# A change to a kernel

A Trainium2 kernel in raw Bass. Each change is traced through the code before it is run; then its result is given, and at the end why.

## The inputs

The reference program's inputs, by name, type and shape:

~~~text
L0_attn_u: float32 [4, 1024, 256]
L0_attn_in_w: float32 [256, 768]
L0_attn_in_b: float32 [768]
L0_attn_short_w: float32 [768, 3]
L0_attn_short_b: float32 [768]
L0_attn_mlp_w1: float32 [3, 64]
L0_attn_mlp_b1: float32 [64]
L0_attn_mlp_w2: float32 [64, 64]
L0_attn_mlp_b2: float32 [64]
L0_attn_mlp_w3: float32 [64, 64]
L0_attn_mlp_b3: float32 [64]
L0_attn_mlp_wo: float32 [64, 256]
L0_attn_freq: float32 [1, 64]
L0_attn_filt_bias: float32 [256]
L0_attn_out_w: float32 [256, 256]
L0_attn_out_b: float32 [256]
L0_ffn_w1: float32 [1024, 256]
L0_ffn_b1: float32 [1024]
L0_ffn_w2: float32 [256, 1024]
L0_ffn_b2: float32 [256]
L0_c: float32 [4, 256]
L0_wmod: float32 [256, 1536]
L1_attn_Wq: float32 [256, 1024]
L1_attn_Wk: float32 [256, 256]
L1_attn_Wv: float32 [256, 256]
L1_attn_Wo: float32 [1024, 256]
L1_ffn_Wr: float32 [256, 8]
L1_ffn_br: float32 [8]
L1_ffn_W1: float32 [8, 256, 256]
L1_ffn_b1: float32 [8, 256]
L1_ffn_W2: float32 [8, 256, 256]
L1_ffn_b2: float32 [8, 256]
L1_c: float32 [4, 256]
L1_wmod: float32 [256, 1536]
~~~

## The kernel

This version passes the check below. Parts that the changes do not touch are left out, as marked.

~~~python
from contextlib import ExitStack
import numpy as np
import concourse.bass as bass
from concourse import mybir
F32 = mybir.dt.float32
F32R = mybir.dt.float32r
U32 = mybir.dt.uint32
ALU = mybir.AluOpType
ACT = mybir.ActivationFunctionType
AX = mybir.AxisListType.X
P = 128
B, L, D = 4, 1024, 256
NT = L // P
ND = D // P
HALF = 512
NHALF = L // HALF
EPS = 1e-5
S = 256
NB = L // S
ST = S // P
FILT = 64
EMB = 3
INNER = 3 * D
# ... lines 24 to 26 left out
HID = 1024
NH1 = HID // P
HEADS, KV, HD = 16, 4, 64
GQ = HEADS // KV
QCOL, KCOL, VCOL = 0, HEADS * HD, (HEADS + KV) * HD
QKV = (HEADS + 2 * KV) * HD
# ... lines 33 to 57 left out
    return [(w, i) for w, i in rows if w < HEADS]
EXPERTS, TOPK = 8, 2
# ... lines 60 to 66 stand in the diff
        "mod_picked": 2, "conv_done": 6, "vx_done": 2, "y_dve": 7, "prod_done": 3, "re_read": 1, "yv_done": 4,
        "var_done": 8, "hrow_done": 32, "h_lo_done": 16, "g_lo_done": 16, "rope_a": 20, "rope_done_dve": 2,
        "rope_lo": 10, "nm_done": 16, "low_dve": 80, "inverse_done": 16, "oT_done": 16, "top_done": 1,
        "w1_split": 2, "x_done": 1, "tap_made": 1, "edge_done": 6, "gates_mixed": 1, "bias_added": 6, "y_pool": 3,
        "rstd_done": 8, "causal_made": 1, "rope_done": 8, "v_done": 4, "low_pool": 112, "x_loaded": 16,
        "gates_loaded": 16, "first_rows0": 64, "first_cols": 64, "first_rows1": 64, "m_loaded0": 128,
        "q_loaded2": 160, "k_loaded1": 96, "m_loaded1": 128, "rope_stored0": 48, "q2_loaded0": 112,
# ... lines 74 to 79 stand in the diff
ROUND = float(1.5 * 2 ** 23)
def shape_constants():
# ... lines 82 to 99 left out
    rope = np.tile(np.stack([cos.T, sin.T], axis=1), (P // (HD // 2), 1, 1))
    c = lambda a: np.ascontiguousarray(a, dtype=np.float32)
    return {"fwd": c(fwd), "inv": c(inv), "zT": c(z.T), "decay": c(decay), "rope": c(rope)}
def adaln_hyena_binffn_gqa_moe(nc, d, out, gate_scratch, kf_scratch, q_scratch, k_scratch, inverse_scratch, scratch):
    es = ExitStack()
    with es:
        def sb(name, shape, dt=F32, stack=es):
            return stack.enter_context(nc.sbuf_tensor(name, shape, dt))
        def sem(name):
            return es.enter_context(nc.semaphore(name))
# ... lines 110 to 112 left out
        wqkv = sb("wqkv", [P, 2, ND, QKV], F32R)
        wo = sb("wo", [P, HEADS * HD // P, D])
        rope = sb("rope", [P, 2, L])
        mrow = sb("mrow", [P, L])
        wr = sb("wr", [P, 2, ND, EXPERTS], F32R)
# ... lines 118 to 125 left out
        alpha1 = sb("alpha1", [P, NH1])
        rows = sb("rows", [P, 2, D])
        alpha2 = sb("alpha2", [P, D])
        modT = sb("modT", [P, 2, 4, ND, B])
# ... lines 130 to 146 left out
        zT = tmp[0:EMB, :, :, :].rearrange("p a b n -> p (a b n)")
        gabs, gsgn = hfull[0:B, 0, :], hfull[0:B, 1, :]
        with ExitStack() as a:
            in_w = sb("in_w", [P, 2, ND, INNER], F32R, a)
            sgn1 = sb("sgn1", [P, ND, HID], F32R, a)
# ... lines 152 to 154 left out
            with ExitStack() as ak:
                inv = sb("inv", [P, 3 * ST, S], F32, ak)
                Kf = sb("Kf", [P, NB, 3, ST * D], F32, ak)
                with ExitStack() as a0:
                    fwd_old = sb("fwd_old", [P, ST, 2 * S], F32, a0)
                    kern = sb("kern", [P, NT, D], F32, a0)
                    decay = sb("decay", [P, NT, D], F32, a0)
                    w2T = sb("w2T", [P, NH1, D], F32, a0)
                    fw1 = sb("fw1", [EMB, FILT], F32, a0)
                    fw23 = sb("fw23", [FILT, 2, FILT], F32, a0)
                    fwo = sb("fwo", [FILT, D], F32, a0)
                    fb = sb("fb", [FILT, 4], F32, a0)
                    ang = sb("ang", [FILT, L], F32, a0)
                    sine = sb("sine", [FILT, L], F32, a0)
                    wr_raw = sb("wr_raw", [P, ND, EXPERTS], F32, a0)
                    cT = sb("cT", [P, 2, ND, B], F32, a0)
                    grow = sb("grow", [B, 2, 2 * D], F32, a0)
                    ones = sb("ones", [P, P], F32, a0)
                with ExitStack() as a1:
# ... lines 174 to 176 left out
                    vrow = sb("vrow", [P, NT, D], F32, a1)
# ... lines 178 to 183 stand in the diff
                    (1, 3): three(spare[:, 3 * ST * D:]), (2, 2): work[:, 0:3, :]}
# ... lines 185 to 237 left out
        def stored_at(k):
            if k in (0, 2):
                return k_scratch[:, :, k // 2 * HALF:(k // 2 + 1) * HALF]
# ... lines 241 to 256 stand in the diff
                 "m_loaded1", "v_copied",
# ... lines 258 to 261 left out
        for n in names:
# ... lines 263 to 274 stand in the diff
            return at(f"q_loaded{u % QRING}", 32 * (u // QRING + (u % QRING > 0)))
# ... lines 276 to 298 left out
        class Banks:
            def __init__(self):
                self.reset()
            def reset(self):
                self.low, self.batch = 0, 0
                self.at, self.uses, self.frees, self.owner, self.chunk = 0, [0] * 8, [0] * 8, [None] * 8, {}
            def take(self, pe, key, n=1, until=None, at=None, counted=True):
                if at is None:
                    while self.at % n:
                        self.at += 1
                    b = self.low + self.at % (8 - self.low)
                    self.at += n
                else:
                    b = at
                for q in range(b, b + n):
                    if self.owner[q] is not None:
                        pe.wait_ge(*self.owner[q])
                self.uses[b] += counted
                if until is None:
                    self.frees[b] += 1
                    until = (freed[b], self.frees[b])
                for q in range(b, b + n):
                    self.owner[q] = until
                self.chunk[self.batch, key] = (b, self.uses[b])
                return b
            def held(self, key):
                return self.chunk[self.batch, key][0]
            def wait(self, eng, key):
# ... lines 327 to 346 stand in the diff
                for n, (a, c, q) in enumerate(pairs):
                    i = mm(o, lhs(a, q), rhs(c, q), start=n == 0, stop=n == len(pairs) - 1)
                return i
            def sign_mm(o, lhs, rhs, pairs):
# ... lines 351 to 398 stand in the diff
                        if m:
                            terms_ += [(fwd, ST * (m - 1) + q, q) for q in range(ST)]
                        for n, (tab, t, q) in enumerate(terms_):
# ... lines 402 to 416 stand in the diff
                            pe.wait_ge(*at("hrow_done", k * NT + t + 1))
                        i = tr(ps[:, b, u * P:(u + 1) * P], hrow[:, t, dt * P:(dt + 1) * P], ident[:, :])
# ... lines 419 to 426 stand in the diff
                for e in range(2):
                    b = bk.take(pe, ("rope", k, e), until=at("rope_a", 2 * k + e + 1))
                    h, c = k % 2 if k >= 4 else k // 2, col + e * P
                    split_mm(ps[:, b, :], lambda a, q: wqkv[:, a, q, c:c + P],
                             lambda a, q: hT[:, a, q, h * HALF:(h + 1) * HALF], ND).then_inc(ready[b], 1)
# ... lines 432 to 477 left out
            def values(u, c, j):
                g, n = u // GQ, NBLK * u + 4 * c + j
                lo, hi = max(c * HALF, j * P), (c + 1) * HALF
                if j == 0:
                    bk.take(pe, ("pv", u, c), until=at("o_done", NHALF * u + c + 1), at=c, counted=False)
                    if u == c == 0:
                        pe.wait_ge(*at("v_done", NT // 2))
                pe.wait_ge(*at("exp_done", n + 1))
                o = ps[0:HD + 1, c, lo - c * HALF:HALF]
                high, low = psplit[:, n % PRING, 0, 0:hi - lo], psplit[:, n % PRING, 1, 0:hi - lo]
                mm(o, vhi[:, g, j, :], high, start=j == 0, stop=False)
                mm(o, vlo[:, g, j, :], high, start=False, stop=False)
                pe.wait_ge(*low_made(n))
                mm(o, vhi[:, g, j, :], low, start=False, stop=j == 4 * c + 3).then_inc(s["pv_done"], 1)
# ... lines 492 to 504 left out
            def spectra(j):
                pe.wait_ge(*at("vrow_done", NHALF * (ND - 1) + j // 2 + 1))
                b = bk.take(pe, ("vf", j), 3, at=VBANK[j],
                            until=spectrum_read(j))
# ... lines 509 to 532 left out
            def long_out(h):
                pe.wait_ge(*at("yv_done", ND * (h + 1)))
                for t in range(4 * h, 4 * h + 4, 2):
# ... lines 536 to 540 left out
                    i.then_inc(ready[b], 1)
            def route():
                h_ready(LN_MOE, 0)
                b = bk.take(pe, ("router",))
                split_mm(ps[0:1, b, 0:EXPERTS], lambda a, q: hT[:, a, q, 0:1], lambda a, q: wr[:, a, q, :], ND)\
# ... lines 546 to 553 stand in the diff
                        gated_rows(0)
# ... lines 555 to 613 left out
                for n in range(NBLK - LAG, NBLK):
                    values(HEADS - 1, *BLOCKS[n])
                def attended(t, u, b, some):
                    for q in some:
# ... lines 618 to 623 stand in the diff
                    for u in range(2):
                        attended(t, u, b, range(HEADS // 2 - 1))
                pe.wait_ge(*at("oT_done", HEADS))
                for t, b in first:
                    attended(t, 0, b, (HEADS // 2 - 1,))
                    attended(t, 1, b, (HEADS // 2 - 1,)).then_inc(ready[b], 1)
# ... lines 630 to 640 left out
                for k in range(TOPK):
                    pe.wait_ge(*at("w1_split", k + 1))
                    for h in range(NHALF):
                        if k == 0 and h:
                            h_ready(LN_MOE, h)
                        for n in range(ND):
                            b = bk.take(pe, ("moe1", k, h, n), until=at("egelu_done", (k * NHALF + h) * ND + n + 1))
                            split_mm(ps[:, b, :], lambda a, q: w1s[:, k, a, q, n * P:(n + 1) * P],
                                     lambda a, q: hT[:, a, q, h * HALF:(h + 1) * HALF], ND).then_inc(ready[b], 1)
# ... lines 650 to 652 left out
                for t in range(0, NT, 2):
                    b = bk.take(pe, ("moe2", t))
                    pe.wait_ge(*at("egelu_done", ND * NHALF + ND * (t // 4 + 1)))
                    for u in range(2):
                        for n in range(TOPK * ND):
                            i = mm(ps[:, b, u * D:(u + 1) * D], geT[:, n, (t + u) * P:(t + u + 1) * P],
                                   w2e[:, n // ND, n % ND, :], start=n == 0, stop=n == TOPK * ND - 1)
# ... lines 660 to 684 stand in the diff
                    b = bk.wait(act, ("ln", k, h, dt))
                    if n >= 2:
                        act.wait_ge(*at("h_lo_done", n - 1))
                    args = {"bias": mod[:, 0, dt:dt + 1], "scale": mod[:, 1, dt:dt + 1]}
# ... lines 689 to 699 stand in the diff
                    act.wait_ge(*at("rest_stored1", 16 * 2))
# ... lines 701 to 706 left out
                A(split_of(k)[:, 0], turned(k)[:, 0:2, :], ACT.Copy).then_inc(s["rope_hi"], 1)
            def turn_maxima(u):
                b = bk.wait(act, ("nm", u))
# ... lines 710 to 757 left out
            for bi in range(B):
                begin(bi)
                act.wait_ge(*at("tap_made", 1))
                for n, e in enumerate(E_ORDER):
# ... lines 762 to 765 left out
                    dst = tapped(e)
# ... lines 767 to 820 left out
                for k in range(TOPK):
                    act.wait_ge(*at(f"expert_loaded{k}", 16 * 3))
                    for h in range(NHALF):
                        for n in range(ND):
                            b = bk.wait(act, ("moe1", k, h, n))
                            A(geT[:, k * ND + n, h * HALF:(h + 1) * HALF], ps[:, b, :], ACT.Gelu,
                              bias=b1e[:, k, n:n + 1]).then_inc(s["egelu_done"], 1)
                if bi + 1 < B:
                    for h in range(NHALF):
# ... lines 830 to 838 stand in the diff
                    .then_inc(freed[b], 1)
# ... lines 840 to 847 stand in the diff
                V.tensor_scalar(gsgn, grow[:, layer, :], 0.0, 2.0, ALU.is_ge, ALU.mult)
                dve.drain()
                V.tensor_scalar(gabs, gabs, 0.25, None, ALU.max)
                V.tensor_scalar(gsgn, gsgn, -1.0, None, ALU.add)
# ... lines 852 to 859 stand in the diff
                    b = bk.wait(dve, ("filter", layer, h))
                    V.tensor_scalar(ang[:, h * HALF:(h + 1) * HALF], ps[0:FILT, b, :], fb[:, layer:layer + 1],
                                    fb[:, 3:4], ALU.add, ALU.mult).then_inc(freed[b], 1)
# ... lines 863 to 867 left out
                V.scalar_tensor_tensor(out=ang[:, :], in0=turn[:, :], scalar=-TWO_PI_HI, in1=ang[:, :],
                                       op0=ALU.mult, op1=ALU.add)
                dve.drain()
                V.scalar_tensor_tensor(out=ang[:, :], in0=turn[:, :], scalar=-TWO_PI_LO, in1=ang[:, :],
                                       op0=ALU.mult, op1=ALU.add)
# ... lines 873 to 895 stand in the diff
            def normed(k, h, src):
# ... lines 897 to 901 left out
                V.tensor_scalar(var[:, four], mv[:, four, 1], EPS, None, ALU.add).then_inc(s["var_done"], 1)
                dve.wait_ge(*at("rstd_done", k * NHALF + h + 1))
                for t in range(4 * h, 4 * h + 4):
                    V.tensor_scalar(hrow[:, t, :], src[:, t, :], mv[:, t, 0:1], rstd[:, t:t + 1],
                                    ALU.subtract, ALU.mult).then_inc(s["hrow_done"], 1)
            def h_low(k, h):
                for dt in range(ND):
                    n = (k * NHALF + h) * ND + dt
                    cols = slice(h * HALF, (h + 1) * HALF)
                    dve.wait_ge(*at("hT_done", n + 1))
                    V.tensor_tensor(hT[:, 1, dt, cols], hfull[:, n % 2, :], hT[:, 0, dt, cols].bitcast(F32),
                                    ALU.subtract).then_inc(s["h_lo_done"], 1)
            def split(dst, src, done=None):
                V.tensor_copy(dst[0], src)
                dve.drain()
                i = V.tensor_tensor(dst[1], src, dst[0].bitcast(F32), ALU.subtract)
                if done is not None:
                    i.then_inc(done, 1)
            def pick_first(bi):
# ... lines 921 to 941 stand in the diff
                for t in tiles or range(4 * h, 4 * h + 4, 2):
                    b = bk.wait(dve, (name, t))
                    r = (t // 2) % 2
                    V.tensor_tensor(tmp[:, r, :, :], ps[:, b, :].rearrange("p (t n) -> p t n", t=2),
                                    gate.unsqueeze(1).broadcast_to([P, 2, D]), ALU.mult).then_inc(freed[b], 1)
# ... lines 947 to 962 left out
                V.tensor_tensor(r[:, 1, :], r[:, 1, :], r[:, 2, :], ALU.add).then_inc(s["rope_done_dve"], 1)
# ... lines 964 to 987 left out
            def scale(u):
# ... lines 989 to 1010 left out
            for bi in range(B):
# ... lines 1012 to 1015 left out
                for n, e in enumerate(E_ORDER):
                    dst = tapped(e)
                    b = bk.wait(dve, ("up", n, 1)) - 1
# ... lines 1019 to 1024 left out
                    V.scalar_tensor_tensor(out=dst[:, 2:L], in0=u[:, 0:L - 2], scalar=short_w[:, e, 0:1],
                                           in1=dst[:, 2:L], op0=ALU.mult, op1=ALU.add).then_inc(s["conv_done"], 1)
                    if n == 3:
                        dve.drain()
                        dve.wait_ge(*at("vx_done", 1))
                        V.tensor_tensor(vx[:, 1, :], vx[:, 1, :], x1[:, :], ALU.mult).then_inc(s["vx_done"], 1)
                for i in range(NB):
                    multiply(0, i, Yf[i]).then_inc(s["y_dve"], 1)
                for i in range(1, NB):
                    multiply(1, i, made[1, i]).then_inc(s["prod_done"], 1)
                dve.wait_ge(*at("y_pool", 1))
# ... lines 1036 to 1040 left out
                V.tensor_tensor(Yf[2], Yf[2], made[2, 2], ALU.add).then_inc(s["y_dve"], 1)
                multiply(3, 3, spectrum(3))
                dve.wait_ge(*at("y_pool", 3))
                V.tensor_tensor(Yf[3], Yf[3], spectrum(2), ALU.add).then_inc(s["y_dve"], 1)
                dve.drain()
                V.tensor_tensor(Yf[3], Yf[3], spectrum(3), ALU.add).then_inc(s["y_dve"], 1)
# ... lines 1047 to 1053 left out
                for h in range(NHALF):
                    for n in range(NH1):
# ... lines 1056 to 1063 left out
                        V.tensor_tensor(gT[:, 1, n, cols], gfull[:, m % 4, :], gT[:, 0, n, cols].bitcast(F32),
                                        ALU.subtract).then_inc(s["g_lo_done"], 1)
                add_to_x("ffn2", 0, escale[:, 0, :], bias=2)
                normed(LN_ATT, 0, x)
                add_to_x("ffn2", 1, escale[:, 0, :], bias=2, tiles=(4,))
# ... lines 1069 to 1074 stand in the diff
                turn_and_add(1)
                low(0)
# ... lines 1077 to 1123 left out
                if bi + 1 < B:
                    pick_first(bi + 1)
                    dve.wait_ge(*at("x_next_loaded", 16))
                    dve.wait_ge(*at("hT_done", (LN_MOE + 1) * NHALF * ND))
# ... lines 1128 to 1132 left out
                for h in range(NHALF):
                    add_to_x("moe2", h, escale[:, 1, :], bias=3, norm_follows=False)
# ... lines 1135 to 1141 stand in the diff
            G.memset(mrow[:, :], 0.0)
            G.memset(neghalf[:, :], -0.5)
# ... lines 1144 to 1148 left out
            pool.drain().then_inc(s["const_made"], 1)
            def normed(k, h):
                four = slice(4 * h, 4 * h + 4)
                pool.wait_ge(*at("var_done", k * NHALF + h + 1))
                G.tensor_tensor(rstd[:, four], var[:, four], neghalf[:, four], ALU.pow).then_inc(s["rstd_done"], 1)
# ... lines 1154 to 1161 left out
            G.tensor_tensor(tap_b[:, :], tap_b[:, :], edge[:, :, 0], ALU.add)
            pool.drain()
            G.tensor_scalar(edge[:, :, :], edge[:, :, :], -1.0, 0.0, ALU.mult, ALU.add)
# ... lines 1165 to 1171 stand in the diff
                                        terms[:, n, :].unsqueeze(1).broadcast_to([P, 2, D]), ALU.add)
                q.then_inc(s["bias_added"], 1)
            def normed_then_bias(k, h, n):
                normed(k, h)
                pool.wait_ge(*at("hrow_done", k * NT + 4 * h + 4))
# ... lines 1177 to 1188 left out
                G.tensor_tensor(r[:, 1, :], r[:, 1, :], r[:, 2, :], ALU.add).then_inc(s["rope_done"], 1)
# ... lines 1190 to 1196 left out
            for bi in range(B):
# ... lines 1198 to 1254 left out
                pool.wait_ge(*at("hrow_done", LN_MOE * NT + NT))
                for h in range(NHALF):
# ... lines 1257 to 1316 stand in the diff
                    sp.wait_ge(*at("rope_lo", k + 1))
                    dma(stored_at(k), flat_split(k)).then_inc(rope_stored(k)[0], 16)
                def load_key(g, cols, done):
                    one = k_scratch[g * 32:(g + 1) * 32, :, cols]
                    dma(khl[0:HD, g % 2, cols].bitcast(F32), one[:, 0:2]).then_inc(done, 16)
                    dma(khl[HD:P, g % 2, cols].bitcast(F32), one[:, 2:4]).then_inc(done, 16)
                    dma(k2[0:HD, g % 2, cols].bitcast(F32), one[:, 0:2]).then_inc(done, 16)
# ... lines 1324 to 1387 left out
                sp.wait_ge(*at("top_done", 1))
                chosen = [bass.ds(nc.sync.value_load(topi[0:1, k:k + 1], min_val=0, max_val=EXPERTS - 1), 1)
                          for k in range(TOPK)]
                for k, one in enumerate(chosen):
                    dma(w1e[:, k, :, :], d["W1"][one].rearrange("e p q n -> p (e q) n")).then_inc(s[f"w1_loaded{k}"], 16)
                for k, one in enumerate(chosen):
                    for dst, src in ((w2e[:, k, :, :], d["W2"][one].rearrange("e p q n -> p (e q) n")),
                                     (b1e[:, k, :], d["b1"][one].rearrange("e p q -> p (e q)")),
                                     (b2e[:, k, :], d["b2"][one, :].broadcast_to([P, D]))):
                        dma(dst, src, allow_slow_non_contiguous=True).then_inc(s[f"expert_loaded{k}"], 16)
# ... lines 1398 to 1404 stand in the diff
                                     + [(Kf[:, :, :, :].rearrange("p m k n -> p (m k n)"), kf_scratch),
                                        (out_w[:, :, :], d["out_w"]), (fwd[:, :, :], d["fwd"][:, 0]),
                                        (inv[:, :, :], d["inv"])]):
                        dma(dst, src).then_inc(s["l0_loaded"], 16)
                    sp.wait_ge(*at("l0_loaded", 16 * 7))
                sp.wait_ge(*at("x_done", 1))
                dma(out[bi:bi + 1, :, :].rearrange("a (t p) n -> p (a t) n", p=P), x[:, :, :])\
                    .then_inc(stored, 16)
            sp.wait_ge(stored, 16 * B)
# ... lines 1414 to 1423 left out
    o["L0_ffn_w1"] = tiles(g["L0_ffn_w1"], NH1)
    o["w1T"] = tiles(np.ascontiguousarray(g["L0_ffn_w1"].T), ND)
    o["w2T"] = tiles(np.ascontiguousarray(g["L0_ffn_w2"].T), NH1)
    o["in_w"] = tiles(g["L0_attn_in_w"], ND)
    o["out_w"] = tiles(g["L0_attn_out_w"], ND)
    o["wo"] = tiles(g["L1_attn_Wo"], HEADS * HD // P)
    o["wr"] = tiles(g["L1_ffn_Wr"], ND)
# ... lines 1431 to 1441 left out
    o["wqkv"] = tiles(np.concatenate([q, k, g["L1_attn_Wv"]], axis=1), ND)
# ... lines 1443 to 1447 left out
    o["wmod0"] = tiles(g["L0_wmod"], ND)
    o["wmod1"] = tiles(g["L1_wmod"], ND)
    return o
def kernel(**inputs):
# ... lines 1452 to 1459 left out
    gate_scratch = nc.dram_tensor("gate_scratch", (B, 4 * D), F32, kind="Internal").ap()
# ... lines 1461 to 1469 left out
~~~

## The check

Each version is built for the chip and then run in the instruction-level simulator with its race detector on. The run must end, and the outputs must be finite and agree with the reference within bounds. A version can fail by a data race, a semaphore race, a deadlock, NaN or inf, wrong values, a read of memory that it has not written, or a refusal by the build. The simulator fills memory that was never written with NaN and refuses most reads of bytes that still belong to an earlier tile. The race detector takes semaphore waits and drains, with what follows from them, as order. Queue order serves between TensorE's matmuls and transposes, except in the row-tile case below; on another engine it does not order a compute instruction's write after an earlier compute instruction's read, whatever the distance. It also counts as data races, when nothing orders them, two engines on one PSUM bank and 32-partition quadrant, reads included; two matmuls from different row tiles of one tiling mode into one bank and quadrant; and two Pool instructions in which different Q7 cores both read or both write the same 16 partitions, the cores being counted from each operand's start partition. A wait on an engine's compute instruction covers its earlier compute instructions. Most reads of SBUF or PSUM bytes last written under another tensor's name are refused, padding included.

## Change 1, to the kernel above

~~~diff
--- before.py
+++ after.py
@@ -60,7 +60,7 @@
 E_ORDER = (4, 2, 5, 3, 0, 1)
 VBANK = (0, 3, 0, 3)
 LN_FFN, LN_ATT, LN_MOE, LN_NEXT = range(4)
-NLOADED = 16
+NLOADED = 11
 EACH = {"re_done": 4, "pv_done": 192, "tap_done": 12, "vrow_done": 4, "re_copied": 4, "hT_done": 16,
         "gelu_done": 16, "rope_hi": 10, "v_copied": 4, "rest_stored0": 32, "next_loaded": 48, "rest_stored1": 32,
         "q_loaded1": 160, "q2_loaded1": 128, "nmr_done": 16, "exp_done": 192, "o_done": 32, "egelu_done": 8,
@@ -74,6 +74,8 @@
         "q_loaded0": 160, "sum_loaded": 256, "inverse_stored": 256, "inverse_loaded": 256, "rope_stored1": 48,
         "k_loaded0": 48, "w1_loaded0": 16, "w1_loaded1": 16, "expert_loaded0": 48, "expert_loaded1": 48,
         "x_next_loaded": 16, "l0_loaded": 112}
+SETUP = -1
+MADE = {"mod_picked": 1, "var_done": 2, "rstd_done": 2, "hrow_done": 8, "hT_done": 4, "h_lo_done": 4}
 PI_DOWN = 3.1415925
 TWO_PI_HI = 6.28125
 TWO_PI_LO = float(2 * np.pi - 6.28125)
@@ -178,6 +180,10 @@
                     Ya = sb("Ya", [P, NB - 1, 3, ST * D], F32, a1)
             turn, w1rows = sine, hrow
             wraw = spare[:, 0:ND * 6 * D].rearrange("p (q n) -> p q n", q=ND)
+            wmod = [wraw, Kf[:, 0:2, :, :].rearrange("p m k n -> p m (k n)")]
+            in_raw = Kf[:, 3, :, :].rearrange("p k n -> p (k n)").rearrange("p (q n) -> p q n", q=ND)
+            qkv_raw = [wo[:, :, :].rearrange("p q n -> p (q n)")[:, 0:QKV],
+                       rope[:, :, :].rearrange("p c n -> p (c n)")[:, 0:QKV]]
             three = lambda flat: flat[:, 0:3 * ST * D].rearrange("p (k n) -> p k n", k=3)
             Yf = [Ya[:, i, :, :] for i in range(NB - 1)] + [three(spare[:, :])]
             made = {(1, 1): work[:, 0:3, :], (1, 2): three(hrow[:, :, :].rearrange("p t n -> p (t n)")),
@@ -241,16 +247,14 @@
             h, g = (k // 2, 0) if k < 4 else (k % 2, k // 2 - 1)
             return q_scratch[g % 2, :, :, h * HALF:(h + 1) * HALF]
         ps = es.enter_context(nc.psum_tensor("ps", [P, 8, HALF], F32))
-        bar = sem("bar")
-        go = {e: sem("go_" + e) for e in ("tensor", "vector", "scalar", "gpsimd")}
         weights_stored = sem("weights_stored")
         stored = sem("stored")
-        names = ["loaded", "loaded_filter", "loaded_c", "loaded_windows", "const_made", "filter_angle",
+        names = ["loaded", "loaded_filter", "loaded_layers", "loaded_c", "loaded_windows", "loaded_mod0", "loaded_mod1", "loaded_in", "loaded_qkv", "loaded_w1", "loaded_w2", "loaded_rows", "const_made", "filter_angle",
                  "filter_sine", "kern_done", "kf_copied", "kf_mixed", "re_done", "re_copied", "re_read", "abs_done", "silu_done", "gate_rows", "gate_stored",
                  "mod_picked", "x_loaded", "x_next_loaded", "gates_loaded", "gates_mixed", "var_done",
                  "rstd_done", "hrow_done", "hT_done", "bias_added", "tap_made", "tap_done", "edge_done", "conv_done", "vx_done",
                  "vrow_done", "prod_done", "y_dve", "y_pool", "yv_done", "gelu_done", "g_lo_done", "h_lo_done",
-                 "w1_split", "sgn_done", "raw_used", "loaded_raw", "l0_loaded", "rope_a", "rope_done", "rope_done_dve", "rope_hi",
+                 "w1_split", "sgn_done", "raw_used", "qkv_split", "loaded_late", "l0_loaded", "rope_a", "rope_done", "rope_done_dve", "rope_hi",
                  "rope_lo", "rest_stored0", "rest_stored1", "rope_stored0", "rope_stored1", "first_rows0", "first_rows1", "first_cols", "next_loaded",
                  "q_loaded0",
                  "q_loaded1", "q_loaded2", "q2_loaded0", "q2_loaded1", "k_loaded0", "k_loaded1", "v_done", "nm_done", "nmr_done", "m_loaded0",
@@ -263,12 +267,11 @@
             s[n] = sem(n)
         ready = [sem(f"ready{i}") for i in range(8)]
         freed = [sem(f"freed{i}") for i in range(8)]
-        cleared = list(s.values()) + ready + freed
-        nums = [q.num for q in cleared]
-        assert nums == list(range(nums[0], nums[0] + len(nums)))
-        now = {"batch": 0}
+        now = {"batch": SETUP}
         def at(name, n):
-            return s[name], n + now["batch"] * EACH.get(name, 0)
+            if now["batch"] == SETUP:
+                return s[name], n
+            return s[name], n + MADE.get(name, 0) + now["batch"] * EACH.get(name, 0)
         def m_loaded(u):
             return at(f"m_loaded{u % 2}", 16 * (u // 2 + 1))
         def q_loaded(u):
@@ -327,20 +330,16 @@
                 b, use = self.chunk[self.batch, key]
                 eng.wait_ge(ready[b], use)
                 return b
-        banks = {"setup": Banks(), "batch": Banks()}
+        bk = Banks()
         def begin(bi):
-            now["batch"] = banks["batch"].batch = bi
-            banks["batch"].at = 0
-        def part_ends(eng, name):
-            eng.drain().then_inc(bar, 1)
-            eng.wait_ge(go[name], 1)
-            eng.sem_clear(go[name])
+            now["batch"] = bk.batch = bi
+            bk.at = 0
         def tapped(e):
             return {0: x0[:, e % ND, :], 1: x1[:, :], 2: vx[:, e % ND, :]}[e // ND]
         block = es.enter_context(nc.Block())
         @block.tensor
         def _(pe):
-            begin(0)
+            begin(SETUP)
             mm, tr = nc.tensor.matmul, nc.tensor.transpose
             def split_mm(o, lhs, rhs, tiles):
                 pairs = [(a, c, q) for q in range(tiles) for a, c in ((0, 0), (0, 1), (1, 0))]
@@ -351,48 +350,43 @@
                 for n, (a, q) in enumerate(pairs):
                     i = mm(o, lhs(a, q), rhs(a, q), start=n == 0, stop=n == len(pairs) - 1)
                 return i
-            def modulation(layer):
-                pe.wait_ge(*at("silu_done", 1))
-                pe.wait_ge(*at("loaded_raw", 16 * (layer + 1)))
-                b = bk.take(pe, ("modT", layer))
-                for n, kind in enumerate((0, 1, 3, 4)):
+            MOD_BANK, GATE_BANK = (2, 5), (3, 4)
+            KINDS = (0, 1, 3, 4)
+            def modulation(layer, some):
+                if some[0] == 0:
+                    pe.wait_ge(*at("silu_done", 1))
+                    pe.wait_ge(*at(f"loaded_mod{layer}", 16))
+                    bk.take(pe, ("modT", layer), at=MOD_BANK[layer])
+                b = bk.held(("modT", layer))
+                for n in some:
                     for dt in range(ND):
                         o = (n * ND + dt) * B
                         for q in range(ND):
-                            i = mm(ps[:, b, o:o + B], wraw[:, q, kind * D + dt * P:kind * D + (dt + 1) * P],
+                            i = mm(ps[:, b, o:o + B], wmod[layer][:, q, KINDS[n] * D + dt * P:KINDS[n] * D + (dt + 1) * P],
                                    cT[:, layer, q, :], start=q == 0, stop=q == ND - 1)
-                i.then_inc(ready[b], 1)
-                b = bk.take(pe, ("gate", layer))
+                if some[-1] == 3:
+                    i.then_inc(ready[b], 1)
+            def gate(layer):
+                b = bk.take(pe, ("gate", layer), at=GATE_BANK[layer])
                 for n, kind in enumerate((2, 5)):
                     for q in range(ND):
                         i = mm(ps[0:B, b, n * D:(n + 1) * D], cT[:, layer, q, :],
-                               wraw[:, q, kind * D:(kind + 1) * D], start=q == 0, stop=q == ND - 1)
+                               wmod[layer][:, q, kind * D:(kind + 1) * D], start=q == 0, stop=q == ND - 1)
                 i.then_inc(ready[b], 1)
-            bk = banks["setup"]
-            pe.wait_ge(*at("loaded_filter", 16 * 9))
-            for layer in range(3):
+            def filtered(layer):
+                pe.wait_ge(*at("loaded_layers", 16 * 5) if layer else at("loaded_filter", 16 * 4))
                 if layer:
                     pe.wait_ge(*at("filter_sine", layer))
                 for h in range(NHALF):
-                    b = bk.take(pe, ("filter", layer, h))
+                    b = bk.take(pe, ("filter", layer, h), at=h)
                     w = fw1[:, :] if layer == 0 else fw23[:, layer - 1, :]
                     src = zT if layer == 0 else sine
                     mm(ps[0:FILT, b, :], w, src[:, h * HALF:(h + 1) * HALF], start=True, stop=True)\
                         .then_inc(ready[b], 1)
-                if layer != 1:
-                    modulation(layer // 2)
-            pe.wait_ge(*at("filter_sine", 3))
-            for t in range(0, NT, 2):
-                b = bk.take(pe, ("kern", t), until=at("kern_done", t // 2 + 1))
-                for u in range(2):
-                    i = mm(ps[:, b, u * D:(u + 1) * D], sine[:, (t + u) * P:(t + u + 1) * P], fwo[:, :],
-                           start=True, stop=True)
-                i.then_inc(ready[b], 1)
-            pe.wait_ge(*at("loaded_windows", 16 * 3))
-            pe.wait_ge(*at("kern_done", NT // 2))
-            for m in range(NB):
+            def kernel_spectrum(m):
                 for c in range(2):
-                    b = bk.take(pe, ("kf", m, c), until=(s[("kf_copied", "kf_mixed")[c]], m + 1))
+                    b = bk.take(pe, ("kf", m, c), until=at(("kf_copied", "kf_mixed")[c], m + 1),
+                                at=(6 + 2 * m + c) % 8)
                     for ft in range(ST):
                         col = (c * ST + ft) * P
                         terms_ = [(fwd_old, ST * m + q, q) for q in range(ST)]
@@ -402,15 +396,34 @@
                             i = mm(ps[:, b, ft * D:(ft + 1) * D], tab[:, q, col:col + P], kern[:, t, :],
                                    start=n == 0, stop=n == len(terms_) - 1)
                     i.then_inc(ready[b], 1)
+            filtered(0)
+            modulation(0, (0, 1, 2))
+            filtered(1)
+            modulation(0, (3,))
+            gate(0)
             pe.wait_ge(*at("const_made", 1))
             pe.wait_ge(*at("abs_done", 1))
-            b = bk.take(pe, ("alpha2",))
+            b = bk.take(pe, ("alpha2",), at=GATE_BANK[1])
             for q in range(NH1):
                 i = mm(ps[:, b, 0:D], ones[:, :], w2T[:, q, :], start=q == 0, stop=q == NH1 - 1)
             i.then_inc(ready[b], 1)
+            filtered(2)
+            modulation(1, (0, 1, 2, 3))
+            pe.wait_ge(*at("filter_sine", 3))
+            for t in range(0, NT, 2):
+                b = bk.take(pe, ("kern", t), until=at("kern_done", t // 2 + 1), at=(6, 7, 0, 1)[t // 2])
+                for u in range(2):
+                    i = mm(ps[:, b, u * D:(u + 1) * D], sine[:, (t + u) * P:(t + u + 1) * P], fwo[:, :],
+                           start=True, stop=True)
+                i.then_inc(ready[b], 1)
+            gate(1)
+            pe.wait_ge(*at("loaded_windows", 16 * 3))
+            pe.wait_ge(*at("kern_done", NT // 2))
+            kernel_spectrum(0)
             def normed(k, h):
                 for dt in range(ND):
-                    b = bk.take(pe, ("ln", k, h, dt), until=at("hT_done", (k * NHALF + h) * ND + dt + 1))
+                    b = bk.take(pe, ("ln", k, h, dt), until=at("hT_done", (k * NHALF + h) * ND + dt + 1),
+                                at=(2, 3, 5, 4)[2 * h + dt] if now["batch"] == SETUP else None)
                     for u in range(4):
                         t = 4 * h + u
                         if dt == 0:
@@ -419,8 +432,8 @@
                     i.then_inc(ready[b], 1)
             for h in range(NHALF):
                 normed(0, h)
-            part_ends(pe, "tensor")
-            bk = banks["batch"]
+            for m in range(1, NB):
+                kernel_spectrum(m)
             def h_ready(k, h):
                 pe.wait_ge(*at("h_lo_done", (k * NHALF + h + 1) * ND))
             def project(k, col):
@@ -546,8 +559,8 @@
                     .then_inc(ready[b], 1)
             for bi in range(B):
                 begin(bi)
+                pe.wait_ge(*at("h_lo_done", 0))
                 if bi:
-                    pe.wait_ge(*at("h_lo_done", 0))
                     pe.wait_ge(*at("l0_loaded", 0))
                 for n, e in enumerate(E_ORDER):
                     if n == 4:
@@ -618,6 +631,7 @@
                         i = mm(ps[:, b, u * D:(u + 1) * D], oT[:, q, (t + u) * P:(t + u + 1) * P], wo[:, q, :],
                                start=q == 0 and (u == 0 or t >= 4), stop=q == HEADS // 2 - 1 and (u == 1 or t >= 4))
                     return i
+                pe.wait_ge(*at("loaded_late", 16 * 2))
                 pe.wait_ge(*at("oT_done", HEADS - 2))
                 first = [(t, bk.take(pe, ("out1", t))) for t in (0, 2)]
                 for t, b in first:
@@ -660,25 +674,34 @@
                     i.then_inc(ready[b], 1)
         @block.scalar
         def _(act):
-            begin(0)
+            begin(SETUP)
             A = nc.scalar.activation
-            bk = banks["setup"]
+            load = nc.scalar.dma_start
+            load(cT[:, :, :, :], d["cT"], allow_slow_non_contiguous=True).then_inc(s["loaded_c"], 16)
+            load(wmod[0], d["wmod0"]).then_inc(s["loaded_mod0"], 16)
+            load(w2T[:, :, :], d["w2T"]).then_inc(s["loaded_w2"], 16)
+            load(wmod[1], d["wmod1"]).then_inc(s["loaded_mod1"], 16)
+            load(in_raw, d["in_w"]).then_inc(s["loaded_in"], 16)
             act.wait_ge(*at("loaded_c", 16))
             A(cT[:, :, :, :], cT[:, :, :, :], ACT.Silu).then_inc(s["silu_done"], 1)
-            for layer in range(3):
+            def sines(layer):
                 act.wait_ge(*at("filter_angle", layer + 1))
                 A(sine[:, :], ang[:, :], ACT.Sin).then_inc(s["filter_sine"], 1)
-            act.wait_ge(*at("loaded", 16 * NLOADED))
-            A(sgn1[:, :, :], x[:, :, :].rearrange("p t n -> p (t n)").rearrange("p (q n) -> p q n", q=ND), ACT.Sign)\
-                .then_inc(s["sgn_done"], 1)
+            sines(0)
+            act.wait_ge(*at("loaded_w2", 16))
             A(sgn2[:, :, :], w2T[:, :, :], ACT.Sign).then_inc(s["sgn_done"], 1)
             act.drain()
             A(w2T[:, :, :], w2T[:, :, :], ACT.Abs).then_inc(s["abs_done"], 1)
-            for m in range(NB):
+            sines(1)
+            act.wait_ge(*at("loaded_w1", 16))
+            A(sgn1[:, :, :], x[:, :, :].rearrange("p t n -> p (t n)").rearrange("p (q n) -> p q n", q=ND), ACT.Sign)\
+                .then_inc(s["sgn_done"], 1)
+            sines(2)
+            b = bk.wait(act, ("alpha2",))
+            A(alpha2[:, :], ps[:, b, 0:D], ACT.Copy, scale=1.0 / HID).then_inc(freed[b], 1)
+            def copy_spectrum(m):
                 b = bk.wait(act, ("kf", m, 0))
                 A(Kf[:, m, 2, :], ps[:, b, :], ACT.Copy).then_inc(s["kf_copied"], 1)
-            b = bk.wait(act, ("alpha2",))
-            A(alpha2[:, :], ps[:, b, 0:D], ACT.Copy, scale=1.0 / HID).then_inc(freed[b], 1)
             def normed(k, h, mod):
                 for dt in range(ND):
                     n = (k * NHALF + h) * ND + dt
@@ -689,11 +712,12 @@
                     A(hfull[:, n % 2, :], ps[:, b, :], ACT.Identity, **args)
                     A(hT[:, 0, dt, h * HALF:(h + 1) * HALF], ps[:, b, :], ACT.Identity, **args)\
                         .then_inc(s["hT_done"], 1)
+            copy_spectrum(0)
             act.wait_ge(*at("mod_picked", 1))
             for h in range(NHALF):
                 normed(0, h, modn)
-            part_ends(act, "scalar")
-            bk = banks["batch"]
+            for m in range(1, NB):
+                copy_spectrum(m)
             def high(k):
                 act.wait_ge(*rope_sum(k))
                 if k == 4:
@@ -830,9 +854,8 @@
                         normed(LN_NEXT, h, modn)
         @block.vector
         def _(dve):
-            begin(0)
+            begin(SETUP)
             V = nc.vector
-            bk = banks["setup"]
             def modulation(layer):
                 b = bk.wait(dve, ("modT", layer))
                 V.tensor_copy(modT[:, layer, :, :, :].rearrange("p k t b -> p (k t b)"), ps[:, b, 0:4 * ND * B])\
@@ -840,8 +863,10 @@
                 dve.drain()
                 for k in (1, 3):
                     V.tensor_scalar(modT[:, layer, k, :, :], modT[:, layer, k, :, :], 1.0, None, ALU.add)
+            def copy_gate(layer):
                 b = bk.wait(dve, ("gate", layer))
                 V.tensor_copy(grow[:, layer, :], ps[0:B, b, :]).then_inc(freed[b], 1)
+            def bound_gate(layer):
                 dve.drain()
                 V.scalar_tensor_tensor(out=gabs, in0=grow[:, layer, :], scalar=-1.0, in1=grow[:, layer, :],
                                        op0=ALU.mult, op1=ALU.max)
@@ -852,8 +877,8 @@
                 dve.drain()
                 V.tensor_tensor(grow[:, layer, :], gabs, gsgn, ALU.mult).then_inc(s["gate_rows"], 1)
                 dve.drain()
-            dve.wait_ge(*at("loaded_filter", 16 * 9))
-            for layer in range(3):
+            def angles(layer):
+                dve.wait_ge(*at("loaded_layers", 16 * 5) if layer else at("loaded_filter", 16 * 4))
                 if layer:
                     dve.wait_ge(*at("filter_sine", layer))
                 for h in range(NHALF):
@@ -873,23 +898,26 @@
                 dve.drain()
                 V.tensor_scalar(ang[:, :], ang[:, :], PI_DOWN, -PI_DOWN, ALU.min, ALU.max)\
                     .then_inc(s["filter_angle"], 1)
-                if layer == 0:
-                    modulation(0)
+            def mix_spectrum(m):
+                b = bk.wait(dve, ("kf", m, 1))
+                dve.wait_ge(*at("kf_copied", m + 1))
+                V.tensor_tensor(Kf[:, m, 0, :], ps[:, b, :], Kf[:, m, 2, :], ALU.subtract)
+                V.tensor_tensor(Kf[:, m, 1, :], ps[:, b, :], Kf[:, m, 2, :], ALU.add).then_inc(s["kf_mixed"], 1)
+            angles(0)
+            angles(1)
+            modulation(0)
+            angles(2)
+            copy_gate(0)
+            dve.wait_ge(*at("loaded_rows", 16))
+            V.reduce_sum(alpha1[:, :], w1rows[:, :, :], AX, apply_absolute_value=True)
+            modulation(1)
+            V.tensor_scalar(alpha1[:, :], alpha1[:, :], 1.0 / D, None, ALU.mult)
             dve.wait_ge(*at("loaded_windows", 16 * 3))
             for t in range(0, NT, 2):
                 b = bk.wait(dve, ("kern", t))
                 V.tensor_tensor(kern[:, t:t + 2, :], ps[:, b, :].rearrange("p (t n) -> p t n", t=2),
                                 decay[:, t:t + 2, :], ALU.mult).then_inc(s["kern_done"], 1)
-            modulation(1)
-            dve.wait_ge(*at("loaded", 16 * NLOADED))
-            V.reduce_sum(alpha1[:, :], w1rows[:, :, :], AX, apply_absolute_value=True)
-            dve.drain()
-            V.tensor_scalar(alpha1[:, :], alpha1[:, :], 1.0 / D, None, ALU.mult)
-            for m in range(NB):
-                b = bk.wait(dve, ("kf", m, 1))
-                dve.wait_ge(*at("kf_copied", m + 1))
-                V.tensor_tensor(Kf[:, m, 0, :], ps[:, b, :], Kf[:, m, 2, :], ALU.subtract)
-                V.tensor_tensor(Kf[:, m, 1, :], ps[:, b, :], Kf[:, m, 2, :], ALU.add).then_inc(s["kf_mixed"], 1)
+            copy_gate(1)
             def stats(src, tiles):
                 for t in tiles:
                     V.bn_stats(stat[:, t, :], src[:, t, :])
@@ -921,21 +949,26 @@
                 V.tensor_copy(modn[:, :, :].rearrange("p k t -> p (k t)"),
                               modT[:, 0, 0:2, :, :].rearrange("p k t b -> p (k t) b")[:, :, bi:bi + 1]
                               .rearrange("p n b -> p (n b)")).then_inc(s["mod_picked"], 1)
-            dve.wait_ge(*at("loaded_raw", 16 * 3))
-            split([in_w[:, a, :, :] for a in range(2)], wraw[:, :, 0:INNER], s["raw_used"])
-            split([wr[:, a, :, :] for a in range(2)], wr_raw[:, :, :])
-            dve.wait_ge(*at("loaded_raw", 16 * 4))
-            split([wqkv[:, a, :, :] for a in range(2)], wraw[:, :, :])
-            dve.drain()
             pick_first(0)
             dve.wait_ge(*at("x_loaded", 16))
             for h in range(NHALF):
                 stats(x, range(4 * h, 4 * h + 4))
                 normed(0, h, x)
+            dve.wait_ge(*at("loaded_in", 16))
+            split([in_w[:, a, :, :] for a in range(2)], in_raw, s["raw_used"])
             for h in range(NHALF):
                 h_low(0, h)
-            part_ends(dve, "vector")
-            bk = banks["batch"]
+            mix_spectrum(0)
+            for layer in range(2):
+                bound_gate(layer)
+            mix_spectrum(1)
+            dve.wait_ge(*at("loaded_qkv", 16 * 2))
+            for q in range(ND):
+                split([wqkv[:, a, q, :] for a in range(2)], qkv_raw[q], s["qkv_split"])
+            mix_spectrum(2)
+            dve.wait_ge(*at("loaded", 16 * NLOADED))
+            split([wr[:, a, :, :] for a in range(2)], wr_raw[:, :, :])
+            mix_spectrum(3)
             def add_to_x(name, h, gate, bias=0, norm_follows=True, tiles=None):
                 if bias:
                     dve.wait_ge(*at("bias_added", NHALF * (bias - 1) + h + 1))
@@ -1069,6 +1102,7 @@
                 h_low(LN_ATT, 0)
                 add_to_x("ffn2", 1, escale[:, 0, :], bias=2, tiles=(6,))
                 normed(LN_ATT, 1, x)
+                dve.wait_ge(*at("loaded_late", 16 * 2))
                 rotate(0)
                 h_low(LN_ATT, 1)
                 rotate(1)
@@ -1135,7 +1169,7 @@
                 dve.drain().then_inc(s["x_done"], 1)
         @block.gpsimd
         def _(pool):
-            begin(0)
+            begin(SETUP)
             G = nc.gpsimd
             G.memset(ones[:, :], 1.0)
             G.memset(ident[:, :], 0.0)
@@ -1165,7 +1199,6 @@
             pool.drain()
             for h in range(NHALF):
                 normed(0, h)
-            part_ends(pool, "gpsimd")
             def add_bias(h, n):
                 for t in range(4 * h, 4 * h + 4, 2):
                     q = G.tensor_tensor(x[:, t:t + 2, :], x[:, t:t + 2, :],
@@ -1257,60 +1290,54 @@
                     add_bias(h, 2)
         @block.sync
         def _(sp):
-            begin(0)
+            begin(SETUP)
             dma = nc.sync.dma_start
-            for dst, src in ((zT, d["zT"]), (fw1[:, :], d["L0_attn_mlp_w1"]), (fw23[:, 0, :], d["L0_attn_mlp_w2"]),
-                             (fw23[:, 1, :], d["L0_attn_mlp_w3"]), (fwo[:, :], d["L0_attn_mlp_wo"]),
-                             (fb[:, 0:1], d["L0_attn_mlp_b1"]), (fb[:, 1:2], d["L0_attn_mlp_b2"]),
-                             (fb[:, 2:3], d["L0_attn_mlp_b3"]), (fb[:, 3:4], d["L0_attn_freq"])):
+            for dst, src in ((zT, d["zT"]), (fw1[:, :], d["L0_attn_mlp_w1"]),
+                             (fb[:, 0:1], d["L0_attn_mlp_b1"]), (fb[:, 3:4], d["L0_attn_freq"])):
                 dma(dst, src, allow_slow_non_contiguous=True).then_inc(s["loaded_filter"], 16)
-            dma(cT[:, :, :, :], d["cT"], allow_slow_non_contiguous=True).then_inc(s["loaded_c"], 16)
-            dma(wraw[:, :, :], d["wmod0"]).then_inc(s["loaded_raw"], 16)
+            for dst, src in ((fw23[:, 0, :], d["L0_attn_mlp_w2"]), (fb[:, 1:2], d["L0_attn_mlp_b2"]),
+                             (fw23[:, 1, :], d["L0_attn_mlp_w3"]), (fb[:, 2:3], d["L0_attn_mlp_b3"]),
+                             (fwo[:, :], d["L0_attn_mlp_wo"])):
+                dma(dst, src, allow_slow_non_contiguous=True).then_inc(s["loaded_layers"], 16)
+            w1T = x[:, :, :].rearrange("p t n -> p (t n)")
+            dma(w1T, d["w1T"].rearrange("p q n -> p (q n)")).then_inc(s["loaded_w1"], 16)
             for dst, src in ((decay[:, :, :], d["decay"]), (fwd[:, :, :], d["fwd"][:, 0]),
                              (fwd_old[:, :, :], d["fwd"][:, 1])):
                 dma(dst, src).then_inc(s["loaded_windows"], 16)
-            banks["setup"].wait(sp, ("gate", 0))
-            dma(wraw[:, :, :], d["wmod1"]).then_inc(s["loaded_raw"], 16)
-            w1T = x[:, :, :].rearrange("p t n -> p (t n)")
-            loads = [(w1T, d["w1T"].rearrange("p q n -> p (q n)")), (w2T[:, :, :], d["w2T"]),
-                     (w1rows[:, :, :], d["L0_ffn_w1"]), (wr_raw[:, :, :], d["wr"]),
+            dma(w1rows[:, :, :], d["L0_ffn_w1"]).then_inc(s["loaded_rows"], 16)
+            loads = [(wr_raw[:, :, :], d["wr"]),
                      (inv[:, :, :], d["inv"]), (out_w[:, :, :], d["out_w"]),
-                     (wo[:, :, :], d["wo"]), (rope[:, :, :], d["rope"]),
                      (br[:, :], d["L1_ffn_br"]), (in_b[:, :], d["in_b"]),
                      (short_w[:, :, :], d["short_w"]), (short_b[:, :], d["short_b"]), (filt_b[:, :], d["filt_b"]),
                      (ffn_b1[:, :], d["ffn_b1"]), (rows[:, 0, :], d["L0_attn_out_b"].partition_broadcast(P)),
                      (rows[:, 1, :], d["L0_ffn_b2"].partition_broadcast(P))]
             assert len(loads) == NLOADED
+            for q in range(ND):
+                dma(qkv_raw[q], d["wqkv"][:, q, :]).then_inc(s["loaded_qkv"], 16)
+            sp.wait_ge(*at("sgn_done", 2))
+            dma(x[:, :, :], d["x"][0].rearrange("(t p) n -> p t n", p=P)).then_inc(s["x_loaded"], 16)
             for dst, src in loads:
                 dma(dst, src, allow_slow_non_contiguous=True).then_inc(s["loaded"], 16)
-            banks["setup"].wait(sp, ("gate", 1))
-            dma(wraw[:, :, 0:INNER], d["in_w"]).then_inc(s["loaded_raw"], 16)
-            sp.wait_ge(*at("gate_rows", 2))
-            dma(gate_scratch, grow[:, :, :].rearrange("b l n -> b (l n)")).then_inc(s["gate_stored"], 16)
-            sp.wait_ge(*at("sgn_done", 1))
-            dma(x[:, :, :], d["x"][0].rearrange("(t p) n -> p t n", p=P)).then_inc(s["x_loaded"], 16)
-            sp.wait_ge(*at("raw_used", 1))
-            dma(wraw[:, :, :], d["wqkv"]).then_inc(s["loaded_raw"], 16)
             flat = {n: t for n, t in (("in_w", in_w[:, :, :, :].rearrange("p a q n -> p (a q n)")),
                                       ("sgn1", sgn1[:, :, :].rearrange("p q n -> p (q n)")),
                                       ("sgn2", sgn2[:, :, :].rearrange("p q n -> p (q n)")))}
-            sp.wait_ge(*at("sgn_done", 2))
+            sp.wait_ge(*at("qkv_split", 2))
+            for dst, src in ((wo[:, :, :], d["wo"]), (rope[:, :, :], d["rope"])):
+                dma(dst, src).then_inc(s["loaded_late"], 16)
+            sp.wait_ge(*at("raw_used", 1))
             for n in flat:
                 dma(scratch[n], flat[n].bitcast(F32)).then_inc(weights_stored, 16)
+            sp.wait_ge(*at("gate_rows", 2))
+            dma(gate_scratch, grow[:, :, :].rearrange("b l n -> b (l n)")).then_inc(s["gate_stored"], 16)
             sp.wait_ge(*at("kf_mixed", NB))
             dma(kf_scratch, Kf[:, :, :, :].rearrange("p m k n -> p (m k n)")).then_inc(weights_stored, 16)
             sp.wait_ge(*at("gate_stored", 16))
-            sp.wait_ge(bar, 4)
-            sp.sem_clear(range(nums[0], nums[-1] + 1))
-            sp.sem_clear(bar)
-            for e in go:
-                sp.sem_inc(go[e], 1)
             for bi in range(B):
                 begin(bi)
                 if bi:
                     sp.wait_ge(stored, 16 * bi)
-                dma(x[:, :, :], d["x"][bi:bi + 1, :, :].rearrange("a (t p) n -> p (a t) n", p=P))\
-                    .then_inc(s["x_loaded"], 16)
+                    dma(x[:, :, :], d["x"][bi:bi + 1, :, :].rearrange("a (t p) n -> p (a t) n", p=P))\
+                        .then_inc(s["x_loaded"], 16)
                 dma(gates[:, :, :].rearrange("p k n -> p (k n)"),
                     gate_scratch[bi:bi + 1, :].broadcast_to([P, 4 * D])).then_inc(s["gates_loaded"], 16)
                 def store(k):
@@ -1398,7 +1425,7 @@
                 if bi + 1 < B:
                     dma(xn[:, :, :], d["x"][bi + 1:bi + 2, :, :].rearrange("a (t p) n -> p (a t) n", p=P))\
                         .then_inc(s["x_next_loaded"], 16)
-                banks["batch"].wait(sp, ("out1", NT - 2))
+                bk.wait(sp, ("out1", NT - 2))
                 sp.wait_ge(weights_stored, 16 * 4)
                 if bi + 1 < B:
                     for dst, src in ([(flat[n].bitcast(F32), scratch[n]) for n in flat]
~~~

### Trace

1. Hunks in order.
 - NLOADED goes 16 to 11. SETUP and MADE are added, and `at` adds MADE in batches.
 - New views: `wmod` (spare, Kf[0:2]), `in_raw` (Kf[3]) and `qkv_raw` (wo, rope).
 - `bar`, `go`, both `part_ends` sides and the semaphore clear go. Ten load and split semaphores arrive, `loaded_raw` leaves, and one `Banks` serves both parts.
 - TensorE setup is reordered with fixed banks. Spectra 1 to 3 follow the norm transposes.
 - ScalarE issues five loads and reorders its sines, signs and spectrum copies.
 - VectorE splits gate work into `copy_gate` and `bound_gate` and delays it. Weight splits move.
 - Pool loses its barrier. Sync loads are regrouped, and batch 0 no longer reloads x.

2. Shapes. Kf is [128,4,3,512]. Kf[:,0:2] as "p m (k n)" is [128,2,1536], which is wmod1's 6*D by ND. Kf[:,3] has 1536 elements, so in_raw is [128,2,768], with INNER = 768. QKV = 24*64 = 1536, and wo and rope each hold 2048 per partition. `loads` has wr_raw, inv, out_w, br, in_b, short_w, short_b, filt_b, ffn_b1 and two rows: 11.

3. Is the counting right without the clear? Setup makes var_done 2, rstd_done 2, hrow_done 8, hT_done 4, h_lo_done 4 and mod_picked 1, as MADE says. Batch 0 `at("h_lo_done", 0)` is 4. Batch 1 gives 0+4+16 = 20, and LN_NEXT's last increment in batch 0 makes it (3*2+2)*2+4 = 20. x_loaded reaches 16 in setup and 32 in batch 1, equal to 16+1*16. Ready and freed counts run on in the shared object, and owners hold absolute values. The numbers agree.

4. PSUM banks in setup: filter 0,1 three times; modT 2 and 5; gate0 3; alpha2 then gate1 on 4; kern 6,7,0,1; spectrum 0 on 6,7; ln 2,3,5,4; spectra 1 to 3 on 0,1 then 2,3 then 4,5. Each `take` waits for the owner. Gate1 waits freed[4] >= 1 from ScalarE's alpha2 read, and VectorE's `copy_gate(1)` makes it 2. Spectrum 3 waits hT_done 4 (bank 4) and 3 (bank 5). The split modulation keeps bank 2 through `held`, increments ready only after index 3 of KINDS (kind 4), and nobody else touches bank 2 between. No conflict.

5. Can the new order cycle?
 - TensorE filter 1 needs sine 1 and freed[0], freed[1] from `angles(0)`. Alpha2 needs abs_done, which ScalarE gives after sine 1 and the w2 load. Filter 2 needs sine 2, from `angles(1)`, which precedes `modulation(0)` on VectorE.
 - Sine 3 needs `angles(2)`, whose banks come before TensorE's wait on it. Gate1 needs the alpha2 copy, after `sines(2)`.
 - ScalarE ln n=2 needs h_lo_done 1. VectorE reaches that after the in_w split, with loaded_in from ScalarE's own queue.
 - Sync's x load needs sgn_done 2, which needs only w1 and w2. No cycle appears.

6. Does copying spectra destroy raw weights in Kf? Wmod1 is read by `modulation(1, ...)` and `gate(1)`, earlier on TensorE than spectrum 0, whose ready the copiers await. In_raw sits in Kf[3]. ScalarE writes Kf[3,2] after ln n=2 waited h_lo_done 1, and that VectorE instruction follows the in_w split, so the wait covers the split's reads. VectorE's own `mix_spectrum(3)` has `bound_gate` drains after the split. Closed.

7. Same-engine reuse on VectorE. `reduce_sum` writes alpha1, and the scale comes after `modulation(1)`, which drains between them. The same drain separates reading w1rows (hrow) from `normed` writing hrow; queue order alone would not have. `copy_gate` then `bound_gate` has a leading drain. Gabs and gsgn lie in hfull: ScalarE's four writes finished before `h_low` n=3 (hT_done 4), and `bound_gate` drains after those reads. ScalarE's next hfull write depends on batch hrow_done, after those drains.

8. Wo and rope: sync waits `qkv_split` 2, each increment on the last instruction of a split, before loading the real tables. TensorE and VectorE wait loaded_late 32 before `attended` and `rotate`. Any Pool read of rope is in unprinted lines. The printed Pool tail only adds r[1] and r[2].

9. x: batch 0 begins with x from setup, which `normed` only reads. Pool's `add_bias` writes x. It uses terms that should come from gates, and gates_loaded is issued after sync saw kf_mixed 4 and gate_stored, so VectorE's x reads lie before it. The terms code is left out.

10. The removed barrier also separated a0 from a1, which share bytes. TensorE reads of kern and fwd_old end with spectrum 3, before any "up" ready that ScalarE awaits. Late a0 readers are the wr_raw split on VectorE and the grow store on sync. In a0 wr_raw starts near byte 38,700: fwd_old 4096, three of 8192, fw1 256, fw23 512, fwo 1024, fb 16, ang and sine 4096 each sum to 38,672, plus padding. Grow follows.
 In a1 three tensors are unprinted, then vrow 8192 and Ya 18,432. If the three are x0 (8192), x1 (4096) and vx (8192), Ya covers about 28,672 to 47,104 and so both late regions. The tapped outputs end at 20,480, clear of them.

11. Is Ya written before the grow store completes? VectorE writes Ya in `multiply` after its own wr split, with drains between. The gate store could be ordered for VectorE through something after gates_loaded, such as Pool's gates_mixed, whose wait is left out. The printed lines show no direct wait on gate_stored by VectorE, and they do not show one missing either.

12. Parameters: ScalarE in batch 0 needs in_b or tap tables and waits tap_made. Pool makes tap_b and edge from loaded data. Alpha2 reaches Pool through freed[4], gate1 and var_done. PE reads of inv and out_w follow VectorE's wait on loaded 176.

13. Forecast: counts, banks and aliases close. The riskiest new access is VectorE's batch-0 write of Ya over grow while its store may run. It would be ordered by sync's `gate_stored` wait ahead of gates_loaded and by Pool's hand-on in unprinted lines. If that fails, the outcome would be a data race. A pass is more likely.

Verdict before the run: it passes the check (chance of passing: 70 in 100).

### Result

The version failed with a data race.

~~~text
RaceCondition: Single-core race (core 0)
WRITE(Ya) without proper synchronization with prior op READ(grow) that updates gate_stored to 16, but this WRITE only waited on gate_stored >= 0. The prior op is SDMA packets on HWDGE queue of SP (qSPDynamicHW) engines 0,1,2,3 (#33 on engine 0).
Prior Instruction I-23588 :  SP DMACopy wait:S[gate_rows]>=2 out=[dt.float32@gate_scratch_set:[[1024, 4], [1, 1024]]] in=[dt.float32@grow_set:[[1024, 4], [1, 1024]]] queue=qSPDynamicHW mode=Copy oob_is_err=True cce_op=AluOpType.bypass single_packet=False ant_dge_precooked=True  update:S[gate_stored]+=16
Current Instruction I-18167 : DVE TensorTensor out=[dt.float32@Ya_set+1536:[[4608, 128], [1, 1536]]] in=[dt.float32@ps_set:[[4096, 128], [1, 1536]], dt.float32@Kf_set+1536:[[6144, 128], [1, 1536]]] op=AluOpType.mult  update:S[y_dve]++1
~~~

## Trying a fix

Steps 11 and 13 found this: the SP store reading `grow` raises gate_stored to 16, while the VectorE `multiply` writing `Ya` at +1536 has waited only for 0. `multiply(0, i, Yf[i])` therefore needs a direct VectorE wait on gate_stored 16, placed before its loop.

~~~diff
--- before.py
+++ after.py
@@ -1062,4 +1062,5 @@
                         dve.wait_ge(*at("vx_done", 1))
                         V.tensor_tensor(vx[:, 1, :], vx[:, 1, :], x1[:, :], ALU.mult).then_inc(s["vx_done"], 1)
+                dve.wait_ge(*at("gate_stored", 16))
                 for i in range(NB):
                     multiply(0, i, Yf[i]).then_inc(s["y_dve"], 1)
~~~

The store's full count now precedes every VectorE product into `Ya`. `gate_stored` has no entry in EACH or MADE, so 16 holds in every batch. The store needs only setup increments that VectorE gave earlier, so no cycle arises. The remaining risk is a later fault hidden by the first, such as an access in left-out lines that relied on the removed barrier. A pass is more likely. Chance of passing: 76 in 100.

The patched version passed the check.

The pass confirms the missing wait as the cause; the patched version was not run on a chip. Steps 11 and 13 named the pair but took it as probably ordered; that VectorE had waited only for 0 comes from the message. Nor must the wait be a direct one: a VectorE wait on `gates_loaded` 16 would order the pair too, since sync issues that load after it has seen `gate_stored` 16. The patch cures the fault and keeps the change. It gives up only the chance for batch 0's products to run beside the gate store. "The store needs only setup increments that VectorE gave earlier" is too narrow: sync also waits for ScalarE's `sgn_done` 2 before it. VectorE's wait on `x_loaded` already depends on that, so no cycle follows.

## Why change 1 failed

The Trainium skill's DMA page gives the rule: a DMA is known finished only at its full semaphore count.

Before the change, sync waited for the gate store's count and only then incremented `go`, which VectorE awaited in `part_ends`. The change left that wait on sync alone.

A chip has the same unordered pair. If the store is still pending, wrong gate values could reach `gate_scratch` (not run).

The trace in hindsight. Step 11 went wrong, and step 13 repeated it. Step 10 found the right byte overlap and step 11 the right pair, but step 11 then wrote that the printed lines "do not show one missing either". Step 13 assumed the order came from "Pool's hand-on in unprinted lines".

The printed code pointed the other way. The change deletes `part_ends(dve, "vector")` and sync's `sp.sem_inc(go[e], 1)`, and adds no wait on `gate_stored` to VectorE. The printed batch waits of VectorE before `multiply` are on bank readiness and `vx_done`, and the convolution and spectrum products have no need of the gates. With the printed order removed and none added, a data race was the more likely forecast. Left-out lines could still have held an order; the message settles that none did.

Step 11's point that VectorE's own `wr_raw` split is drained before `Ya` is sound. Step 10's layout agrees with the message's offset. The counts recomputed from steps 2, 3 and 10 hold. Step 5 says that `sgn_done` 2 "needs only w1 and w2", which is too narrow: ScalarE issues the `sgn1` activation after `sines(1)`, so it also needs `filter_angle` 2. That adds no cycle.

To carry over. When a change removes an all-engine barrier, list, for races on shared bytes, the accesses before it, those of DMAs included, whose bytes are accessed again after it, with a write on at least one side; add the pairs across it that fall under the check's PSUM bank, row-tile and Pool cases. For each such pair, find an order that still holds without the barrier. Where the earlier access is a DMA's, an order that serves is a wait ahead of the later one, on its own engine or on one that it has waited for, that follows from that DMA's full completion count.
